# A change to a kernel

A Trainium2 kernel in raw Bass. Each change is traced through the code before it is run; then its result is given, and at the end why.

## The inputs

The reference program's inputs, by name, type and shape:

~~~text
L0_attn_x: float32 [4, 256, 256]
L0_attn_Wq: float32 [256, 256]
L0_attn_Wkv_down: float32 [64, 256]
L0_attn_Wk_up: float32 [256, 64]
L0_attn_Wv_up: float32 [256, 64]
L0_attn_Wo: float32 [256, 256]
L0_ffn_w_fc: float32 [1024, 256]
L0_ffn_w_proj: float32 [256, 1024]
~~~

## The kernel

This version passes the check below. Parts that the changes do not touch are left out, as marked.

~~~python
import concourse.bass as bass
from concourse import mybir
from contextlib import ExitStack
B, T, C, L, H, F = 4, 256, 256, 64, 16, 1024
HD = C // H
P = 128
WINDOW, SINK = 64, 4
TT_ = T // P
CC = C // P
FC = F // P
G = 4
NT = H // G
# ... lines 13 to 21 left out
def layer_kernel(nc, x, wq, wkv, wku, wvu, wo, wfc, wproj, c_idf, c_idb, c_mask0, c_mask1,
# ... lines 23 to 29 left out
    with ctx:
        def sb(name, shape, dt):
            return ctx.enter_context(nc.sbuf_tensor(name, shape, dt))
        def sem(name):
            return ctx.enter_context(nc.semaphore(name))
# ... lines 35 to 42 left out
        mov = sb("mov", [BIAS_ROWS, T], bf16)
# ... lines 44 to 81 left out
        un = sb("un", [P, 2], fp32)
# ... lines 83 to 93 left out
        xn = sb("xn", [P, TT_, C], fp32)
        xh = sb("xh", [P, TT_, C], fp16)
        xl = sb("xl", [P, TT_, C], fp16)
        xhT = sb("xhT", [P, 3, TT_, CC, P], fp16)
        xlT = sb("xlT", [P, 3, TT_, CC, P], fp16)
        lat = sb("lat", [P, T], fp16)
        latS = sb("latS", [P, H, SINK], fp16)
        QH = sb("QH", [P, 2, 2, T], fp16)
        QL = sb("QL", [P, 2, 2, T], fp16)
        KH = sb("KH", [P, 2, NT, T], fp16)
        KL = sb("KL", [P, 2, NT, T], fp16)
# ... lines 105 to 114 left out
        E = sb("E", [P, G, NT, T], fp32)
        ES = sb("ES", [2 * H * SINK, T], fp32)
        rden = sb("rden", [P, CC, T], fp32)
        y = sb("y", [P, CC, T], fp32)
        yhT = sb("yhT", [P, CC, T], fp16)
        ylT = sb("ylT", [P, CC, T], fp16)
        xres = sb("xres", [P, TT_, C], fp32)
        att = sb("att", [P, TT_, C], fp32)
# ... lines 123 to 128 stand in the diff
        hsq = sb("hsq", [P, TT_], fp32)
        squares = sb("squares", [P, TT_, F], bf16)
        veh = sb("veh", [P, TT_], fp32)
        rsh = sb("rsh", [P, TT_], fp32)
        a2 = sb("a2", [P, TT_], fp32)
        gh = sb("gh", [P, TT_, F], fp16)
        glo = sb("glo", [P, TT_, F], fp16)
# ... lines 136 to 138 left out
        aux = ctx.enter_context(nc.psum_tensor("aux", [P, 512], fp32))
        acc = ctx.enter_context(nc.psum_tensor("acc", [P, 512], fp32))
        ps_wq, ps_wkv = ring[2][:, 1, :], aux[:, T:T + CC * L]
# ... lines 142 to 146 left out
        ld_x = stage("ld_x", 16); ld_res = stage("ld_res", 16); st_out = stage("st_out", 16)
# ... lines 148 to 152 left out
        w_abs = [sem(f"w_abs{n}") for n in range(2)]; w_tot = sem("w_tot"); means = sem("means"); w_thr = sem("w_thr"); w_sign = [sem(f"w_sign{n}") for n in range(2)]; w_tern = sem("w_tern")
        dve_pro = sem("dve_pro")
        tr_x = sem("tr_x"); xh_0 = sem("xh_0"); xl_0 = sem("xl_0"); mm_lat = stage("mm_lat", 1); mm_q = stage("mm_q", 1)
        mm_k = stage("mm_k", 1); mm_v = stage("mm_v", 1)
        xh_ok = stage("xh_ok", 1); xl_ok = stage("xl_ok", 1); xT_ok = stage("xT_ok", 2 * 16)
        lath_ok = stage("lath_ok", 2); latl_ok = stage("latl_ok", 2); qh_ok = stage("qh_ok", 1); q_ok = stage("q_ok", 1)
        kh_ok = stage("kh_ok", 1); kl_ok = stage("kl_ok", 1); bdh_ok = stage("bdh_ok", 2); bdl_ok = stage("bdl_ok", 2)
        v_ok = stage("v_ok", 1); vs_ok = stage("vs_ok", 1)
        st1_ok = stage("st1_ok", TT_); var1 = stage("var1", TT_); ve1_ok = stage("ve1_ok", 1); rstd1 = stage("rstd1", 1); xn_ok = stage("xn_ok", TT_)
# ... lines 162 to 164 left out
        s2 = stage("s2", 4); s2s = stage("s2s", 1); ex = stage("ex", 4); exs = stage("exs", 1)
# ... lines 166 to 168 left out
        mean_h = stage("mean_h", 1); varh = stage("varh", TT_); row_h = stage("row_h", 2); a2_ok = stage("a2_ok", 1)
        pr = stage("pr", TT_); ffn_ok = stage("ffn_ok", TT_)
        fcT_ok = sem("fcT_ok"); prT_ok = sem("prT_ok"); sparks = sem("sparks"); last_xa = sem("last_xa"); mm_last = sem("mm_last"); last_ok = sem("last_ok"); last_out = sem("last_out")
        att_ok = stage("att_ok", 1); xa_ok = stage("xa_ok", 1); o_ok = stage("o_ok", 1)
        def wait(eng, st, b, k=None):
            s, per = st
            v = b * per + (per if k is None else k)
# ... lines 176 to 182 stand in the diff
            return [("f_q", f, 0, [(q_ok, f, 1)]), ("f_k", f, 0, [(kl_ok, f, 1)]),
                    ("f_v", f, 0, [(v_ok, f, 1), (vs_ok, f, 1), (red1s, f, 1)])]
        def maxima_slot(f, r):
            return [("f_p1", f, r, [(red1, f, r + 1)])]
        def score_slots(b, rounds):
            return [("p2", b, r, [(ex, b, r + 1)]) for r in rounds]
        def fc_slot(a, i):
            return [("fc", a, i, [(gelu, a, i + 1)])]
        ORDER = [("f_tr", 0, 0, [])] + projection_slots(0)
        for r in range(4):
            ORDER += maxima_slot(0, r)
# ... lines 194 to 206 stand in the diff
                ORDER += maxima_slot(f, 0) + maxima_slot(f, 1)
                ORDER += fc_slot(b, 0) + maxima_slot(f, 2) + maxima_slot(f, 3) + fc_slot(b, 1)
                ORDER += fc_slot(f, 0) + fc_slot(f, 1) if f == B - 1 else []
            else:
                ORDER += [("F2", b, 0, [])]
        AT = {(name, b, i): n for n, (name, b, i, _) in enumerate(ORDER)}
        def slot(name, b, i=0):
            return ring[(AT[(name, b, i)] + 2) % 3]
        block = ctx.enter_context(nc.Block())
        @block.sync
        def _(sp):
            sp.dma_start(xin[:, 0], x_v[0]).then_inc(ld_x[0], 16)
            sp.dma_start(idf[:], c_idf).then_inc(ld_id, 16)
            for w, dst, n in ((wku, wku_r, 2), (wvu, wvu_r, 3)):
                for d in range(2):
                    sp.dma_start(dst[:, :, d, :], w.rearrange("(c p) k -> p c k", p=P)).then_inc(ld_w[n], 16)
            sp.dma_start(xin[:, 1], x_v[1]).then_inc(ld_x1, 16)
            sp.dma_start(wfc_r[:], wfc.rearrange("(c p) k -> p c k", p=P)).then_inc(ld_wf, 16)
            for dst, src in ((gmask, c_gmask), (vsmask, c_vsmask), (idb, c_idb), (mask0, c_mask0),
                             (mask1, c_mask1), (msink, c_msink)):
                view = dst[:].bitcast(mybir.dt.uint16) if dst.dtype == bf16 else dst[:]
                sp.dma_start(view, src).then_inc(ld_front, 16)
            sp.dma_start(wpr_r[:], wproj.rearrange("(c p) k -> p c k", p=P)).then_inc(ld_wp, 16)
            for dst, src in ((mov, c_mov), (bias, c_bias), (vsones, c_vsones)):
                view = dst[:].bitcast(mybir.dt.uint16) if dst.dtype == bf16 else dst[:]
                sp.dma_start(view, src).then_inc(ld_const, 16)
            def rows_turned(n):
                wait(sp, mm_q, n - 3)
                wait(sp, fc, n - 3)
                for ok, src, dst in ((xh_ok, xh, xhT), (xl_ok, xl, xlT)):
                    wait(sp, ok, n - 1)
                    sp.dma_start_transpose(dst[:, n % 3].rearrange("p i c n -> p (i c) n"), flat(src)).then_inc(xT_ok[0], 16)
            def hidden_high_turned(b, i):
                wait(sp, pr, b - 1, i + 1)
                wait(sp, gh_ok, b, i + 1)
                sp.dma_start_transpose(ghT[:, i], gh[:, i, :]).then_inc(gT_ok[i][0], 16)
            def hidden_low_turned(b, i):
                wait(sp, glo_ok, b, i + 1)
                sp.dma_start_transpose(gloT[:, i], glo[:, i, :]).then_inc(gT_ok[i][0], 16)
            def first_turned():
                sp.wait_ge(w_tern, 1)
                sp.dma_start_transpose(fcT[:].rearrange("p k c n -> p (k c) n"), tern[:, 0]).then_inc(fcT_ok, 16)
            def second_turned():
                sp.wait_ge(w_tern, 1 + CC)
                sp.dma_start_transpose(prT[:].rearrange("p c k n -> p (c k) n"), tern[:, 1]).then_inc(prT_ok, 16)
            for b in range(B):
# ... lines 253 to 261 stand in the diff
                    first_turned()
                if b + 2 < B:
                    rows_turned(b + 2)
                if b == B - 1:
                    for i in range(TT_):
                        hidden_high_turned(b, i)
                        hidden_low_turned(b, i)
                wait(sp, xa_ok, b - 1)
                sp.dma_start(xres[:], x_v[b]).then_inc(ld_res[0], 16)
                if b:
                    wait(sp, o_ok, b - 1)
# ... lines 273 to 279 stand in the diff
        def _(pool):
            nc.gpsimd.memset(ones[:], 1.0).then_inc(ones_ok, 1)
            nc.gpsimd.memset(wsq[:], 0.0).then_inc(wsq_ok, 1)
            for dst, v in ((neghalf, -0.5), (BDH, 0.0), (BDL, 0.0)):
                nc.gpsimd.memset(dst[:], v).then_inc(memsets, 1)
            for part, v in ((wkT[:], 0.0), (wvT[:, 1], 0.0), (pair_ones[:, 0:3:2], 1.0), (pair_ones[:, 1], 0.0), (spark[:, 0:1], 0.0),
                            (V[:].rearrange("p b j m s d -> p (b j m) s d")[:, :, 1, :], 0.0)):
# ... lines 287 to 313 left out
            def hidden_means(b):
                wait(pool, gelu, b)
                wait(pool, varh, b - 2)
                nc.gpsimd.tensor_scalar(mhn[:, b % 2, :], hsum[:, b % 2, :], -1.0 / F, None, ALU.mult).then_inc(mean_h[0], 1)
# ... lines 318 to 327 left out
            def residual(b):
                wait(pool, ffn_ok, b)
                wait(pool, ld_res, b)
                nc.gpsimd.tensor_tensor(xff[:], ffn[:], xres[:], ALU.add).then_inc(xa_ok[0], 1)
            def result(b):
                wait(pool, xa_ok, b)
# ... lines 334 to 350 stand in the diff
                if b:
                    second_scale(b - 1)
                if b == B - 2:
                    first_scale(B - 1)
# ... lines 355 to 361 stand in the diff
            act.dma_start(wq_r[:], wq.rearrange("(c p) k -> p c k", p=P)).then_inc(ld_w[0], 16)
            act.dma_start(wkv_r[:], wkv).then_inc(ld_w[1], 16)
            act.dma_start(wo_r[:], wo.rearrange("(c p) k -> p c k", p=P)).then_inc(ld_w[4], 16)
            for n, w in enumerate((wq_r, wkv_r, wku_r, wvu_r, wo_r)):
                act.wait_ge(ld_w[n], 32 if n in (2, 3) else 16)
                if n == 0:
# ... lines 368 to 371 left out
            def next_rows(n):
                wait(act, xn_ok, n - 2)
# ... lines 374 to 402 left out
            def hidden(b, i):
# ... lines 404 to 409 left out
                nc.scalar.activation(gl[:, b % 2, i, :], flat(slot("fc", b, i)), ACT.Gelu, scale=a1[:, b % 2, i:i + 1],
                                     accum_out=hsum[:, b % 2, i:i + 1]).then_inc(gelu[0], 1)
            def hidden_squares(b, i):
                if i == 0:
                    wait(act, mean_h, b)
                    wait(act, row_h, b - 1, 1)
                wait(act, gelu, b, i + 1)
                nc.scalar.activation(squares[:, i, :], gl[:, b % 2, i, :], ACT.Square, bias=mhn[:, b % 2, i:i + 1],
                                     accum_out=hsq[:, i:i + 1]).then_inc(varh[0], 1)
            def first_rows_high():
                act.wait_ge(tr_x, 1)
                nc.scalar.activation(xhT[:, 0], slot("f_tr", 0)[:, 0, :].rearrange("p (i c n) -> p i c n", i=TT_, c=CC), ACT.Copy).then_inc(xh_0, 1)
            def rows_high(n):
                wait(act, xn_ok, n)
                wait(act, xT_ok, n - 2)
                nc.scalar.activation(xh[:], xn[:], ACT.Copy).then_inc(xh_ok[0], 1)
            def hidden_high(b, i):
                wait(act, gelu, b, i + 1)
                if b == 0:
                    act.wait_ge(means, 2)
                wait(act, gT_ok[i], b - 1)
                nc.scalar.activation(gh[:, i, :], gl[:, b % 2, i, :], ACT.Copy, scale=gam_r[:, 0:1]).then_inc(gh_ok[0], 1)
            def sink_exponentials(b):
# ... lines 433 to 436 left out
                nc.scalar.activation(ES[:], aux[:, 0:T], ACT.Exp, scale=un[:, 0:1]).then_inc(exs[0], 1)
            def exponentials(b, r):
                tp, gp = divmod(r, 2)
                wait(act, s2, b, r + 1)
                if r == 0:
                    wait(act, pv, b - 1)
                nc.scalar.activation(E[:, 2 * gp:2 * gp + 2, 2 * tp:2 * tp + 2, :].rearrange("p g t q -> p g (t q)"), slot("p2", b, r)[:],
                                     ACT.Exp, scale=un[:, 0:1]).then_inc(ex[0], 1)
            def latents_high(f):
                wait(act, mm_lat, f)
                wait(act, mm_v, f - 1)
                nc.scalar.activation(lat[:], lat_bank(f), ACT.Copy).then_inc(lath_ok[0], 1)
                nc.scalar.activation(latS[:], lat_bank(f)[:, 0:SINK].unsqueeze(1).to_broadcast([P, H, SINK]),
                                     ACT.Copy).then_inc(lath_ok[0], 1)
            def queries_high(f):
                wait(act, mm_q, f)
                wait(act, q_ok, f - 2)
                nc.scalar.activation(flat(QH[:, f % 2]), slot("f_q", f)[:, 0, :], ACT.Copy).then_inc(qh_ok[0], 1)
            def keys_high(f):
                wait(act, mm_k, f)
                wait(act, s2, f - 2)
                nc.scalar.activation(flat(KH[:, f % 2]), flat(slot("f_k", f)), ACT.Copy, scale=KV_SCALE).then_inc(kh_ok[0], 1)
            def values_moved(f):
                wait(act, mm_v, f)
                wait(act, pv, f - 2)
                nc.scalar.activation(V[:, f % 2].rearrange("p j m s d -> p (j m) s d")[:, :, 0:3:2, :], flat(slot("f_v", f))[:, 0:3 * C]
# ... lines 463 to 468 left out
            def ffn_scaled(b, i):
# ... lines 470 to 473 left out
                src = acc[:, i * C:(i + 1) * C] if b == 1 else slot("F2", b)[:, i, 0:C]
                nc.scalar.activation(ffn[:, i, :], src, ACT.Copy, scale=a2[:, i:i + 1]).then_inc(ffn_ok[0], 1)
            def attended(b):
                wait(act, mm_wo, b)
                wait(act, o_ok, b - 1)
                nc.scalar.activation(att[:], acc[:].rearrange("p (i c) -> p i c", i=TT_), ACT.Copy, scale=un[:, 1:2]).then_inc(att_ok[0], 1)
# ... lines 480 to 488 left out
            latents_high(0)
            output_weights()
            queries_high(0)
            weight_signs(0, 0, 1)
            keys_high(0)
            rows_high(1)
            weight_signs(0, 1, 2)
            values_moved(0)
# ... lines 497 to 502 stand in the diff
                if b + 2 < B:
                    next_rows(b + 2)
                if 0 < b and f < B:
                    latents_high(f)
                    queries_high(f)
                if b:
                    attended(a)
# ... lines 510 to 536 stand in the diff
                    ffn_scaled(a, 1)
                if f == B:
# ... lines 539 to 547 stand in the diff
                    hidden(b, 0)
                    attended_high(b, 1)
                    hidden_high(b, 0)
                    hidden(b, 1)
                    hidden_high(b, 1)
                    if f == B - 1:
                        hidden(f, 0)
# ... lines 555 to 559 left out
        def _(dve):
# ... lines 561 to 566 left out
            def squared_norms(k, part):
                dve.wait_ge(w_sqtot, k + 1)
                nc.vector.tensor_scalar(sq[:, part], acc[:, 0:10].rearrange("p (a c) -> p a c", a=5)[:, part, 0], LEAST, None, ALU.max).then_inc(bounds, 1)
# ... lines 570 to 572 left out
            def undo_factors():
# ... lines 574 to 577 left out
                nc.vector.tensor_scalar(un[:], rr[:], root[:, 1:2], 1.0 / (NORM * KV_SCALE), ALU.mult, ALU.mult).then_inc(undo, 1)
            def low(ev, k, lo, src, hi):
                dve.wait_ge(w_ev, ev)
                nc.vector.scalar_tensor_tensor(out=lo, in0=src, scalar=sc[0:src.shape[0], k:k + 1], in1=hi,
                                               op0=ALU.mult, op1=ALU.subtract).then_inc(w_lo, 1)
# ... lines 583 to 597 left out
            def weight_means(n):
                at = slice(n, n + 1)
                dve.wait_ge(w_tot, n + 1)
                did_pro(nc.vector.tensor_reduce(out=gsum[:, at], in_=acc[:, n * N_SUM:(n + 1) * N_SUM], axis=AX.X, op=ALU.add))
# ... lines 602 to 607 left out
                nc.vector.tensor_scalar(pthr[:, at], thr[:, at], 0.5, None, ALU.mult).then_inc(w_thr, 1)
# ... lines 609 to 613 left out
            def first_ternary():
                dve.wait_ge(w_abs[0], N_SUM)
                dve.wait_ge(w_thr, 1)
                nc.vector.scalar_tensor_tensor(out=tern[:, 0], in0=flat(wfc_r), scalar=pthr[:, 0:1], in1=signs[:, 0],
                                               op0=ALU.is_gt, op1=ALU.mult).then_inc(w_tern, 1)
            def second_ternary(c):
                dve.wait_ge(w_abs[1], N_SUM)
                dve.wait_ge(w_thr, 2)
# ... lines 622 to 624 left out
            def second_centred():
# ... lines 626 to 628 left out
                for c in range(CC):
                    nc.vector.tensor_scalar(tern[:, 1, c * F:(c + 1) * F], tern2[:, c * F:(c + 1) * F], tmean[:, c:c + 1], None,
                                            ALU.subtract).then_inc(w_tern, 1)
# ... lines 632 to 642 left out
            def row_norm(n):
                wait(dve, rstd1, n)
                wait(dve, var1, n)
                if n:
                    dve.wait_ge(tr_x, 1)
                wait(dve, xh_ok, n - 2)
                wait(dve, xl_ok, n - 2)
                for i in range(TT_):
                    nc.vector.tensor_scalar(xn[:, i, :], xin[:, n % 2, i, :], mv1[:, n % 2, i, 0:1], rs1[:, i:i + 1],
                                            ALU.subtract, ALU.mult).then_inc(xn_ok[0], 1)
            def first_rows_low():
                dve.wait_ge(xh_0, 1)
                nc.vector.tensor_tensor(xlT[:, 0], slot("f_tr", 0)[:, 0, :].rearrange("p (i c n) -> p i c n", i=TT_, c=CC), xhT[:, 0], ALU.subtract).then_inc(xl_0, 1)
            def rows_low(n):
                wait(dve, xn_ok, n)
                wait(dve, xh_ok, n - 1)
                wait(dve, xT_ok, n - 2)
                nc.vector.tensor_tensor(xl[:], xn[:], xh[:], ALU.subtract).then_inc(xl_ok[0], 1)
            def latents_low(f):
                wait(dve, lath_ok, f)
                nc.vector.tensor_tensor(lat[L:P], lat_bank(f)[L:P], lat[L:P], ALU.subtract).then_inc(latl_ok[0], 1)
                nc.vector.tensor_tensor(latS[L:P], lat_bank(f)[L:P, 0:SINK].unsqueeze(1).to_broadcast([L, H, SINK]), latS[L:P], ALU.subtract).then_inc(latl_ok[0], 1)
            def queries(f):
                wait(dve, qh_ok, f)
                nc.vector.tensor_tensor(flat(QL[:, f % 2]), slot("f_q", f)[:, 0, :], flat(QH[:, f % 2]), ALU.subtract).then_inc(q_ok[0], 1)
            def keys_low(f):
                wait(dve, kh_ok, f)
                nc.vector.scalar_tensor_tensor(out=flat(KL[:, f % 2]), in0=flat(slot("f_k", f)), scalar=KV_SCALE,
                                               in1=flat(KH[:, f % 2]), op0=ALU.mult, op1=ALU.subtract).then_inc(kl_ok[0], 1)
# ... lines 672 to 680 left out
            def sink_values(f):
                wait(dve, v_ok, f)
                wait(dve, pv, f - 1, 1)
                nc.vector.scalar_tensor_tensor(out=vs[:], in0=slot("f_v", f)[:, 1, C:C + P].rearrange("p (h d) -> p h d", d=HD), scalar=KV_SCALE,
                                               in1=vsmask[:].unsqueeze(2).to_broadcast([P, H // 2, HD]), op0=ALU.mult, op1=ALU.mult).then_inc(vs_ok[0], 1)
            def sink_row_maxima(f):
                wait(dve, v_ok, f)
                nc.vector.tensor_reduce(out=flat(smx), in_=slot("f_v", f)[:, 1, 512 - TT_ * H * SINK:512].rearrange("p (h s) -> p h s", s=SINK),
                                        axis=AX.X, op=ALU.max).then_inc(red1s[0], 1)
            def maxima(f, r):
                wait(dve, s1, f, r + 1)
                i, gp = divmod(r, 2)
                nc.vector.tensor_reduce(out=mx[:, i, 8 * gp:8 * gp + 8], in_=slot("f_p1", f, r)[:].rearrange("p a (t k) -> p (a t) k", t=NT),
                                        axis=AX.X, op=ALU.max).then_inc(red1[0], 1)
            def row_maxima(f):
# ... lines 696 to 702 left out
                nc.vector.scalar_tensor_tensor(out=mhl[:, :, 1, :], in0=mm[:], scalar=-1.0, in1=mhl[:, :, 0, :],
                                               op0=ALU.mult, op1=ALU.subtract).then_inc(m_ok[0], 1)
            def maxima_moved(b):
                wait(dve, mT, b)
                wait(dve, s2, b - 1)
                nc.vector.tensor_copy(mov[BLK:BLK + 2 * H, :], aux[BLK:BLK + 2 * H, 0:T // 2].bitcast(bf16)).then_inc(mT_ok[0], 1)
            def hidden_low(b, i):
                wait(dve, gh_ok, b, i + 1)
                wait(dve, gT_ok[i], b - 1)
                nc.vector.scalar_tensor_tensor(out=glo[:, i, :], in0=gl[:, b % 2, i, :], scalar=gam_r[:, 0:1],
                                               in1=gh[:, i, :], op0=ALU.mult, op1=ALU.subtract).then_inc(glo_ok[0], 1)
            def normalised(b, c):
                wait(dve, pv, b, c + 1)
                o = (acc, aux)[c]
                nc.vector.reciprocal(rden[:, c, :], o[:, T:2 * T]).then_inc(rden_ok[0], 1)
# ... lines 718 to 721 left out
                nc.vector.tensor_tensor(y[:, c, :], o[:, 0:T], rden[:, c, :], ALU.mult).then_inc(y_ok[0], 1)
            def attended_low(b, c):
# ... lines 724 to 726 left out
                nc.vector.tensor_tensor(ylT[:, c, :], y[:, c, :], yhT[:, c, :], ALU.subtract).then_inc(yl_ok[0], 1)
            def last_sum(b, i):
                wait(dve, pr, b, i + 1)
                wait(dve, a2_ok, b)
                wait(dve, ld_res, b)
                wait(dve, o_ok, b - 1)
                nc.vector.scalar_tensor_tensor(out=xff[:, i, :], in0=slot("F2", b)[:, i, 0:C], scalar=a2[:, i:i + 1],
# ... lines 734 to 742 stand in the diff
            row_norm(0)
            scale_factors(0, UPPER)
            row_stats(1)
            squared_norms(1, LOWER)
            down_weights_low()
            first_rows_low()
            scale_factors(1, LOWER)
            query_weights_low()
            key_weights_low()
            latents_low(0)
            value_weights_low()
            output_weights_low()
            queries(0)
            row_norm(1)
# ... lines 757 to 761 left out
            sink_row_maxima(0)
            maxima(0, 1)
            maxima(0, 2)
            maxima(0, 3)
            row_maxima(0)
            sink_keys(0, True)
# ... lines 768 to 811 stand in the diff
                    maxima(f, 1)
                    normalised(b, 1)
                    attended_low(b, 0)
                    attended_low(b, 1)
                    maxima(f, 2)
                    maxima(f, 3)
                    row_maxima(f)
                else:
                    hidden_low(b, 0)
                    hidden_low(b, 1)
# ... lines 822 to 830 left out
        def _(pe):
# ... lines 832 to 834 left out
            def take(name, b, i=0):
                n = taken[0]
                taken[0] += 1
                assert ORDER[n][:3] == (name, b, i), (ORDER[n][:3], name, b, i)
                if n >= 3:
                    for st, at, k in ORDER[n - 3][3]:
                        wait(pe, st, at, k)
                    if n == 3:
                        pe.wait_ge(xl_0, 1)
                    if n == 4:
                        pe.wait_ge(w_lo, N_LO)
                return ring[(n + 2) % 3]
            def kept_busy(n, bank):
                pe.wait_ge(ones_ok, 1)
                for _ in range(n):
                    nc.tensor.matmul(bank[:, 0:P], ones[:], ones[:], start=True, stop=True)
# ... lines 851 to 872 left out
            def weight_norms(k, part):
# ... lines 874 to 876 left out
                nc.tensor.matmul(acc[:, 2 * part.start:2 * part.stop], ones[:], flat(wsq[:, part]), start=True, stop=True).then_inc(w_sqtot, 1)
            def weight_totals(n):
                pe.wait_ge(w_abs[n], N_SUM)
                pe.wait_ge(bounds, 2)
                if n:
                    pe.wait_ge(w_thr, n)
                nc.tensor.matmul(acc[:, n * N_SUM:(n + 1) * N_SUM], ones[:], wsum[:, n, :], start=True, stop=True).then_inc(w_tot, 1)
            def transposed_rows():
                s = take("f_tr", 0)
                for i in range(TT_):
                    wait(pe, xn_ok, 0, i + 1)
                    for c in range(CC):
                        last = nc.tensor.transpose(s[:, 0, i * C + c * P:i * C + (c + 1) * P], xn[:, i, c * P:(c + 1) * P], idf[:])
                last.then_inc(tr_x, 1)
            def latents(f):
                if f == 0:
                    pe.wait_ge(xh_0, 1)
# ... lines 894 to 902 stand in the diff
                                                start=(n == 0 and c == 0), stop=(n == 2 and c == CC - 1))
                last.then_inc(mm_lat[0], 1)
            def q_products(f, tiles=(0, 1)):
                if f == 0:
                    pe.wait_ge(w_ev, 2)
                s = take("f_q", f) if 0 in tiles else slot("f_q", f)
                for u in tiles:
                    for n, (x_half, w_half) in enumerate(((0, 0), (1, 0), (0, 1))):
                        if f == 0 and u == 0 and w_half:
                            pe.wait_ge(w_lo, 3)
                        for c in range(CC):
                            last = nc.tensor.matmul(s[:, 0, u * T:(u + 1) * T].rearrange("p (i n) -> p i n", i=TT_),
                                                    wqT[:, w_half, c, u * P:(u + 1) * P], (xhT, xlT)[x_half][:, f % 3, :, c, :],
                                                    start=(n == 0 and c == 0), stop=(n == 2 and c == CC - 1), skip_group_check=True)
                if 1 in tiles:
                    last.then_inc(mm_q[0], 1)
            def k_products(f):
                wait(pe, lath_ok, f)
                wait(pe, latl_ok, f)
                if f == 0:
                    pe.wait_ge(w_lo, N_K)
                    pe.wait_ge(memsets, N_SET)
                s = take("f_k", f)
                for t in range(NT):
                    if f == 0 and t == 2:
                        pe.wait_ge(w_lo, N_V)
                    for w_half in range(2):
                        last = nc.tensor.matmul(s[:, t // 2, (t % 2) * T:(t % 2 + 1) * T],
                                                wkT[:, w_half, t % 2, t // 2 * G:t // 2 * G + G].rearrange("p g e d -> p (g e d)"), lat[:],
                                                start=(w_half == 0), stop=(w_half == 1), skip_group_check=True)
                last.then_inc(mm_k[0], 1)
            def v_products(f):
                s = take("f_v", f)
                for j in range(3):
                    for w_half in range(2):
                        last = nc.tensor.matmul(s[:, j // 2, (j % 2) * C:(j % 2 + 1) * C], lat[:, BLK * j:BLK * j + P],
# ... lines 939 to 955 left out
            def window_maxima(f, r):
# ... lines 957 to 959 left out
                s = take("f_p1", f, r)
# ... lines 961 to 971 left out
            def window_maxima_paired(f, i):
                pair = []
                for r in (2 * i, 2 * i + 1):
                    s = take("f_p1", f, r)
# ... lines 976 to 985 left out
            def fc_tile(b, i):
                pe.wait_ge(fcT_ok, 16)
                s = take("fc", b, i)
# ... lines 989 to 993 left out
            def maxima_transposed(b):
                wait(pe, m_ok, b)
                wait(pe, y_ok, b - 1)
                if b == 0:
                    wait(pe, latl_ok, 0)
                for i in range(TT_):
                    last = nc.tensor.transpose(aux[BLK:BLK + 2 * H, 0:T // 2].bitcast(bf16)[:, i * P:(i + 1) * P],
                                               mhl[:, i].rearrange("p a h -> p (a h)"), idb[:])
                last.then_inc(mT[0], 1)
            def sink_scores(b):
# ... lines 1004 to 1009 left out
                for d in range(2):
                    nc.tensor.matmul(aux[d * n:(d + 1) * n, 0:T], bias[:, 2 * H, 0:n], mov[:], start=True, stop=False, skip_group_check=True)
                for u in range(2):
                    for K, q in ((BDH, QH), (BDH, QL), (BDL, QH)):
                        for d in range(2):
                            last = nc.tensor.matmul(aux[d * n:(d + 1) * n, 0:T], K[:, u, :], q[:, b % 2, u, :], start=False,
                                                    stop=(u == 1 and K is BDL), skip_group_check=True)
                last.then_inc(s2s[0], 1)
            def window_scores_paired(b, tp):
                pair = []
                for gp in range(2):
                    s = take("p2", b, 2 * tp + gp)
                    pair.append(s)
                    for j in range(2):
                        for a in range(2):
                            hm = NT * (2 * gp + a) + 2 * tp + j
                            nc.tensor.matmul(s[:, a, T * j:T * j + BLK], bias[:, hm, :], mov[:, 0:BLK],
                                             start=(j == 0), stop=False, skip_group_check=True)
                            nc.tensor.matmul(s[:, a, T * j + BLK:T * j + T], bias[:, H + hm, :], mov[:, BLK:T],
                                             start=False, stop=False, skip_group_check=True)
                for j in range(2):
                    t = 2 * tp + j
                    for q0, n, k0 in ((0, P, 0), (P, BLK, BLK), (P + BLK, BLK, P)):
                        for K, q in ((KH, QH), (KH, QL), (KL, QH)):
                            for g in range(G):
                                last = nc.tensor.matmul(pair[g // 2][:, g % 2, T * j + q0:T * j + q0 + n], K[32 * g:32 * g + 32, b % 2, t, k0:k0 + P],
                                                        q[32 * g:32 * g + 32, b % 2, t // 2, q0:q0 + n], start=False, stop=True, skip_group_check=True)
                last.then_inc(s2[0], 2)
            def second_product(b, i, o):
                wait(pe, gT_ok[i], b)
                pe.wait_ge(prT_ok, 16)
                if b == 1 and i == 0:
                    wait(pe, att_ok, b)
                for k in range(FC):
                    for src in (ghT, gloT):
                        last = nc.tensor.matmul(o.rearrange("p (c n) -> p c n", n=P), src[:, i, k, :], prT[:, :, k, :],
                                                start=((i == 0 or b != 1) and k == 0 and src is ghT),
                                                stop=(k == FC - 1 and src is gloT), skip_group_check=True)
                last.then_inc(pr[0], 1)
            def values(b, c):
                n = H * SINK
                wait(pe, ex, b, 2 * c + 2)
                if c == 0:
                    wait(pe, vs_ok, b)
                    wait(pe, v_ok, b)
                    wait(pe, exs, b)
                    wait(pe, att_ok, b - 1)
                    if b == 2:
                        wait(pe, ffn_ok, 1)
                    if b + 1 < B:
                        wait(pe, latl_ok, b + 1)
                    for part, w in enumerate((vs, vsones)):
                        for d, o in enumerate((acc, aux)):
                            nc.tensor.matmul(o[:, part * T:(part + 1) * T], w[d * n:(d + 1) * n].rearrange("p h d -> p (h d)"), ES[d * n:(d + 1) * n],
                                             start=(part == 0), stop=False, skip_group_check=True)
                for s in range(2):
                    for q0, m, j in ((0, P, 0), (P, BLK, 1), (P + BLK, BLK, 2)):
                        for part in range(2):
                            for k in range(4):
                                t, g = 2 * c + s, k
                                w = pair_ones[:, s:s + 2, :] if part else V[:, b % 2, j, 4 * c + k, s:s + 2, :]
                                last = nc.tensor.matmul((acc, aux)[c][32 * k:32 * k + 32, part * T + q0:part * T + q0 + m], w.rearrange("p a d -> p (a d)"),
                                                        E[:, g, t, q0:q0 + m], start=False, stop=True, skip_group_check=True)
                last.then_inc(pv[0], 1)
            def output_product(b):
                wait(pe, yh_ok, b)
                wait(pe, yl_ok, b)
                for j in range(TT_):
                    for n, (y_half, w_half) in enumerate(HALVES):
                        for c in range(CC):
                            last = nc.tensor.matmul(acc[:, j * C:(j + 1) * C], (yhT, ylT)[y_half][:, c, j * P:(j + 1) * P], woT[:, w_half, c, :],
                                                    start=(n == 0 and c == 0), stop=(n == 2 and c == CC - 1), skip_group_check=True)
                last.then_inc(mm_wo[0], 1)
            def last_output_product(b):
                for c in range(CC):
# ... lines 1085 to 1088 left out
                    for j, o in enumerate((aux, acc)):
# ... lines 1090 to 1094 left out
            kept_busy(8, ring[0][:, 0, :])
# ... lines 1096 to 1098 left out
            output_weights_in()
            kept_busy(2, ring[0][:, 0, :])
            latents(0)
            q_products(0)
            k_products(0)
            v_products(0)
            for r in range(4):
# ... lines 1106 to 1140 stand in the diff
                        bank = take("F2", 0)
                        for i in range(TT_):
                            second_product(0, i, bank[:, i, 0:C])
                    v_products(f)
                    window_maxima_paired(f, 0)
                    values(b, 1)
                    fc_tile(b, 0)
                    window_maxima_paired(f, 1)
                    fc_tile(b, 1)
                    if f == B - 1:
# ... lines 1151 to 1153 left out
                else:
                    values(b, 0)
                    values(b, 1)
                    last_bank = take("F2", b)
                    for i in range(TT_):
                        second_product(b, i, last_bank[:, i, 0:C])
                    last_output_product(b)
def shape_constants():
# ... lines 1162 to 1167 left out
    q, j = np.arange(T)[:, None], np.arange(T)[None, :]
# ... lines 1169 to 1186 left out
    mov = np.zeros((BIAS_ROWS, T), np.float32)
    mov[0:BLK] = np.tile(np.eye(BLK), (1, T // BLK))
    mov[BLK + 2 * H:] = (sink != 0).T
# ... lines 1190 to 1199 left out
def kernel(**inputs):
# ... lines 1201 to 1209 left out
    args.append(nc.dram_tensor("out_0", (B, T, C), mybir.dt.float32, kind="ExternalOutput").ap())
# ... lines 1211 to 1213 left out
~~~

## The check

Each version is built for the chip and then run in the instruction-level simulator with its race detector on. The run must end, and the outputs must be finite and agree with the reference within bounds. A version can fail by a data race, a semaphore race, a deadlock, NaN or inf, wrong values, a read of memory that it has not written, or a refusal by the build. The simulator fills memory that was never written with NaN and refuses most reads of bytes that still belong to an earlier tile.

## Change 1, to the kernel above

~~~diff
--- before.py
+++ after.py
@@ -123,6 +123,7 @@
         ffn = sb("ffn", [P, TT_, C], fp32)
         xff = sb("xff", [P, TT_, C], fp32)
         ob = sb("ob", [P, TT_, C], fp32)
+        last_ob = sb("last_ob", [P, TT_, C], fp32)
         gl = sb("gl", [P, 2, TT_, F], fp32)
         hsum = sb("hsum", [P, 2, TT_], fp32)
         mhn = sb("mhn", [P, 2, TT_], fp32)
@@ -176,7 +177,7 @@
             if v > 0:
                 eng.wait_ge(s, v)
         def lat_bank(f):
-            return slot("lat", f)[:, 0, 0:T] if f > 1 else aux[:, 0:T]
+            return slot("lat", f)[:, 0, 0:T] if f else aux[:, 0:T]
         x_v = x.rearrange("b (i p) c -> b p i c", p=P)
         out_v = out.rearrange("b (i p) c -> b p i c", p=P)
         def projection_slots(f):
@@ -194,13 +195,10 @@
         for b in range(B):
             f, a = b + 1, b - 1
             second = [("F2", a, 0, [(ffn_ok, a, TT_)])]
-            if 0 < b and f < B:
+            if f < B:
                 q_slot, k_slot, v_slot = projection_slots(f)
                 ORDER += [("lat", f, 0, [(latl_ok, f, 2)]), q_slot] + score_slots(b, (0, 1)) + [k_slot] + score_slots(b, (2, 3))
                 ORDER += (second if b == 1 else []) + [v_slot]
-            elif b == 0:
-                q_slot, *other_slots = projection_slots(f)
-                ORDER += score_slots(b, (0, 1)) + [q_slot] + score_slots(b, (2, 3)) + other_slots
             else:
                 ORDER += score_slots(b, (0, 1)) + second + score_slots(b, (2, 3))
             if f < B:
@@ -253,9 +251,9 @@
                 if b:
                     hidden_high_turned(b - 1, 0)
                     hidden_high_turned(b - 1, 1)
+                    hidden_low_turned(b - 1, 0)
                     if b == 1:
                         second_turned()
-                    hidden_low_turned(b - 1, 0)
                     hidden_low_turned(b - 1, 1)
                 else:
                     rows_turned(1)
@@ -273,7 +271,7 @@
                     sp.dma_start(out_v[b - 1], ob[:]).then_inc(st_out[0], 16)
             for i in range(TT_):
                 sp.wait_ge(last_ok, i + 1)
-                sp.dma_start(out_v[B - 1][:, i, :], ob[:, i, :]).then_inc(last_out, 16)
+                sp.dma_start(out_v[B - 1][:, i, :], last_ob[:, i, :]).then_inc(last_out, 16)
             wait(sp, st_out, B - 2)
             sp.wait_ge(last_out, 16 * TT_)
         @block.gpsimd
@@ -334,17 +332,24 @@
                 wait(pool, att_ok, b)
                 wait(pool, st_out, b - 1)
                 nc.gpsimd.tensor_tensor(ob[:], att[:], xff[:], ALU.add).then_inc(o_ok[0], 1)
+            def second_rows_low():
+                wait(pool, xn_ok, 1)
+                wait(pool, xh_ok, 0)
+                nc.gpsimd.tensor_tensor(xl[:], xn[:], xh[:], ALU.subtract).then_inc(xl_ok[0], 1)
             row_factor(0)
             norms(0, UPPER)
             norms(1, LOWER)
             second_row_factor(0)
             row_factor(1)
             second_row_factor(1)
+            second_rows_low()
             for b in range(B):
                 if b + 1 < B:
                     first_scale(b)
                 if b:
                     hidden_means(b - 1)
+                if b == B - 1:
+                    hidden_means(b)
                 if b + 2 < B:
                     row_factor(b + 2)
                     second_row_factor(b + 2)
@@ -355,7 +360,6 @@
                 if b:
                     residual(b - 1)
                     result(b - 1)
-            hidden_means(B - 1)
             second_scale(B - 1)
         @block.scalar
         def _(act):
@@ -497,6 +501,8 @@
             weight_signs(0, 2, 4)
             weight_magnitudes(0)
             weight_signs(1, 0, 4)
+            latents_high(1)
+            queries_high(1)
             weight_magnitudes(1)
             for b in range(B):
                 f, a = b + 1, b - 1
@@ -510,27 +516,21 @@
                     table_ahead(a, ACT.Exp)
                 sink_exponentials(b)
                 if f == B:
+                    hidden_high(b, 0)
+                    hidden_high(b, 1)
+                exponentials(b, 0)
+                exponentials(b, 1)
+                if f < B:
+                    keys_high(f)
+                if b:
                     hidden_squares(a, 0)
                     hidden_squares(a, 1)
-                exponentials(b, 0)
-                if b == 0:
-                    latents_high(1)
-                exponentials(b, 1)
-                if b == 0:
-                    queries_high(1)
-                elif f < B:
-                    keys_high(f)
-                    hidden_squares(a, 0)
-                    hidden_squares(a, 1)
-                else:
-                    hidden_high(b, 0)
-                    hidden_high(b, 1)
                 if b == 2:
                     ffn_scaled(a, 0)
                     ffn_scaled(a, 1)
                 exponentials(b, 2)
                 exponentials(b, 3)
-                if b == 1:
+                if b + 2 < B:
                     rows_high(b + 2)
                 if b == 1 or f == B:
                     ffn_scaled(a, 0)
@@ -539,9 +539,6 @@
                     hidden_squares(b, 0)
                     hidden_squares(b, 1)
                 if f < B:
-                    if b == 0:
-                        keys_high(1)
-                        rows_high(2)
                     values_moved(f)
                     table_ahead(b, ACT.Gelu)
                     attended_high(b, 0)
@@ -734,9 +731,8 @@
                                                in1=xres[:, i, :], op0=ALU.mult, op1=ALU.add).then_inc(last_xa, 1)
             def last_result(b, i):
                 dve.wait_ge(mm_last, i + 1)
-                wait(dve, st_out, b - 1)
                 dve.wait_ge(last_xa, TT_)
-                nc.vector.scalar_tensor_tensor(out=ob[:, i, :], in0=(aux, acc)[i][:, 0:C], scalar=un[:, 1:2],
+                nc.vector.scalar_tensor_tensor(out=last_ob[:, i, :], in0=(aux, acc)[i][:, 0:C], scalar=un[:, 1:2],
                                                in1=xff[:, i, :], op0=ALU.mult, op1=ALU.add).then_inc(last_ok, 1)
             row_stats(0)
             squared_norms(0, UPPER)
@@ -768,44 +764,40 @@
             dve.wait_ge(ld_const, N_CONST)
             for b in range(B):
                 f, a = b + 1, b - 1
+                if b:
+                    hidden_low(a, 0)
                 if f == B:
-                    hidden_low(a, 0)
                     hidden_low(a, 1)
                 maxima_moved(b)
                 if b == 0:
-                    rows_low(1)
                     undo_factors()
+                    latents_low(1)
                     weight_means(0)
+                    queries(1)
                     first_ternary()
                     weight_means(1)
                     row_stats(2)
-                    latents_low(1)
-                    queries(1)
-                    row_norm(2)
                 elif b == 1:
                     latents_low(2)
                     queries(2)
                     second_ternary(0)
                     second_ternary(1)
                     second_centred()
-                    hidden_low(0, 0)
                     hidden_low(0, 1)
                     row_stats(3)
                 elif b == 2:
                     latents_low(3)
+                    hidden_low(1, 1)
                     queries(3)
-                    hidden_low(1, 0)
-                    hidden_low(1, 1)
                 if f < B:
                     sink_keys(f, False)
                     keys_low(f)
                     sink_keys(f, True)
-                    if b == 0:
-                        rows_low(2)
-                    if b == 1:
-                        row_norm(3)
-                        rows_low(3)
+                    if b + 2 < B:
+                        row_norm(b + 2)
                     normalised(b, 0)
+                    if b + 2 < B:
+                        rows_low(b + 2)
                     sink_values(f)
                     sink_row_maxima(f)
                     maxima(f, 0)
@@ -894,9 +886,7 @@
                     pe.wait_ge(xl_0, 1)
                     pe.wait_ge(w_lo, 2)
                 wait(pe, xT_ok, f - 1)
-                if f == 1:
-                    wait(pe, exs, 0)
-                o = take("lat", f)[:, 0, 0:T] if f > 1 else aux[:, 0:T]
+                o = take("lat", f)[:, 0, 0:T] if f else aux[:, 0:T]
                 for n, (x_half, w_half) in enumerate(HALVES):
                     for c in range(CC):
                         last = nc.tensor.matmul(o.rearrange("p (i n) -> p i n", i=TT_), wkvT[:, w_half, c].rearrange("p d l -> p (d l)"), (xhT, xlT)[x_half][:, f % 3, :, c, :],
@@ -1106,35 +1096,28 @@
                 window_maxima(0, r)
                 kept_busy(2, aux)
             weight_totals(0)
-            kept_busy(4, aux)
             for b in range(B):
                 f, a = b + 1, b - 1
-                if 0 < b and f < B:
+                if f < B:
                     latents(f)
                     q_products(f, (0,))
                 maxima_transposed(b)
-                if 0 < b and f < B:
+                if f < B:
                     q_products(f, (1,))
                 sink_scores(b)
+                window_scores_paired(b, 0)
                 if b == 0:
-                    window_scores_paired(0, 0)
                     weight_totals(1)
-                    latents(1)
-                    q_products(1)
-                    window_scores_paired(0, 1)
-                    k_products(1)
-                else:
-                    window_scores_paired(b, 0)
-                    if f < B:
-                        k_products(f)
-                    if b == 2:
-                        second_product(1, 0, acc[:, 0:C])
-                        second_product(1, 1, acc[:, C:2 * C])
-                    if f == B:
-                        bank = take("F2", a)
-                        for i in range(TT_):
-                            second_product(a, i, bank[:, i, 0:C])
-                    window_scores_paired(b, 1)
+                if f < B:
+                    k_products(f)
+                if b == 2:
+                    second_product(1, 0, acc[:, 0:C])
+                    second_product(1, 1, acc[:, C:2 * C])
+                if f == B:
+                    bank = take("F2", a)
+                    for i in range(TT_):
+                        second_product(a, i, bank[:, i, 0:C])
+                window_scores_paired(b, 1)
                 if f < B:
                     values(b, 0)
                     if b == 1:
~~~

### Trace

1. Hunks in order.
- `last_ob` added in SBUF, [128, 2, 256] fp32.
- `lat_bank(1)` moves from `aux` to ring slot ("lat", 1).
- `ORDER`: b=0 takes the general form lat, f_q, p2 0-1, f_k, p2 2-3, f_v.
- SP: `hidden_low_turned(b-1, 0)` goes before `second_turned()`; final stores read `last_ob`.
- Pool: new `second_rows_low` (writes `xl`, increments `xl_ok`); `hidden_means(3)` moves ahead of `second_scale(2)`.
- ACT: `latents_high(1)`, `queries_high(1)` go before `weight_magnitudes(1)`; `keys_high(1)`, `rows_high(2)`, `hidden_high(3, ·)`, `hidden_squares(2, ·)` move.
- DVE: `last_result` writes `last_ob`, drops the `st_out` wait; `rows_low(1)` removed; `latents_low(1)`, `queries(1)`, `row_norm`, `rows_low`, `hidden_low` move.
- PE `latents`: the `exs` wait for f=1 removed; output goes to a ring slot.
- PE loop: `kept_busy(4, aux)` removed; b=0 follows the general order, `weight_totals(1)` after `window_scores_paired(0, 0)`.

2. `last_ob`. It adds 2 × 256 × 4 = 2048 bytes per partition; the total cannot be formed from the printed lines. `last_result(3, i)` writes `last_ob[:, i, :]` and increments `last_ok`; SP has `sp.wait_ge(last_ok, i + 1)` before the read. The dropped `st_out` wait protected `ob` against the store of batch 2, and `last_result` no longer touches `ob`.

3. `second_rows_low`. All three operands are SBUF, which GpSimd may access. `xn` for rows 1: `wait(pool, xn_ok, 1)` is value 4, reached by `row_norm(1)`. `xh`: `wait(pool, xh_ok, 0)` is value 1, from `rows_high(1)`. Could the next writers overtake these reads? `row_norm(2)` has `wait(dve, xl_ok, n - 2)`, value 1, before rewriting `xn`. `rows_high(2)` waits `xn_ok` 6, hence follows it. `xl_ok` now has two incrementing engines: DVE's `rows_low(2)` has `wait(dve, xT_ok, n - 2)`, value 32, and those transposes waited `xl_ok` 1. Value 1 can therefore only be Pool's increment.

4. Ring positions. n=0 f_tr, 1 f_q0, 2 f_k0, 3 f_v0, 4-7 f_p1, 8 lat1, 9 f_q1, 10-11 p2(0,0-1), 12 f_k1, 13-14 p2(0,2-3), 15 f_v1. `take` waits for the readers of n-3: n=8 `red1` 2, n=9 `red1` 3, n=10 `red1` 4, n=11 `latl_ok` 4, n=12 `q_ok` 2, n=13 `ex` 1, n=14 `ex` 2, n=15 `kl_ok` 2. PE takes in this order: `latents(1)`, `q_products(1, (0,))`, `window_scores_paired(0, 0)`, `k_products(1)`, `window_scores_paired(0, 1)`, `v_products(1)`, so the assert holds. b=1 keeps "F2" before f_v; b=3 is unchanged. The `exs` wait guarded `aux`, which `latents(1)` has left.

5. Does b=0 deadlock? `latents(1)` waits `xT_ok` 32 from `rows_turned(1)`, which needs steps 3's increments only. ACT `latents_high(1)` waits `mm_lat` 2; PE's earlier `weight_totals(0)` needs `w_abs[0]`, and `weight_magnitudes(0)` stands before `latents_high(1)` (its body is left out). DVE: `maxima_moved(0)` needs `mT` 1, `latents_low(1)` needs `lath_ok` 4, `queries(1)` needs `qh_ok` 2, which follows `mm_q` 2 from `q_products(1, (1,))`. `weight_means(1)` needs `w_tot` 2; `weight_totals(1)` needs `w_thr` 1, `w_abs[1]` after `queries_high(1)`, and the take at n=11, all produced earlier. `rows_high(2)` needs `row_norm(2)`, behind `keys_low(1)`, behind `keys_high(1)`, which ACT issues first. Among printed waits the chain resolves; the waits of `sink_scores` and `sink_keys` are left out.

6. `acc` at b=0. Accesses: `weight_totals(0)` writes, `weight_means(0)` reads `acc[:, 0:N_SUM]`, `weight_totals(1)` writes after `pe.wait_ge(w_thr, n)`, `weight_means(1)` reads `in_=acc[:, n * N_SUM:(n + 1) * N_SUM]`, then `values(0, 0)` writes `o[:, part * T:(part + 1) * T]` for `o` = `acc`, columns 0 to 511 on all partitions. What orders that write after the second read?

In the passing version the DVE order was `weight_means(1)`, `row_stats(2)`, `latents_low(1)`, `queries(1)`. So `wait(pe, latl_ok, b + 1)` in `values`, value 4, came from instructions behind `weight_means(1)`.

The new order is `latents_low(1)`, `weight_means(0)`, `queries(1)`, `first_ternary()`, `weight_means(1)`. The PE waits between `weight_totals(1)` and the first matmul of `values(0, 0)`:
- `lath_ok` 4 and `latl_ok` 4 in `k_products(1)`: both producers precede `weight_means(0)`.
- `q_ok` 2 at n=12: `queries(1)` precedes `weight_means(1)`.
- `ex` 1, `ex` 2, `exs` 1: ACT. Its printed waits up to `exponentials(0, 1)` are `mm_lat`, `mm_v`, `mm_q`, `xn_ok` 2 and `s2`. The waits of `sink_exponentials` are left out; the DVE product it reads, `un`, comes from `undo_factors()`, before `weight_means(1)`.
- `vs_ok` 1, `v_ok` 1: from the prologue.
- `att_ok` for b=-1: v = 0, skipped by `if v > 0`.

The first PE wait on a DVE increment behind `weight_means(1)` is `kl_ok` 2 at n=15, in `v_products(1)`, which is issued after `values(0, 0)`. `w_thr` 2 is waited only by DVE's `second_ternary`. The Trainium skill, "PSUM — Partial Sum Buffer", states that two engines on one bank and quadrant at once collide and must be kept apart by a semaphore. The `tensor_reduce` read and the matmul write cover the same bytes of `acc` with no printed semaphore between them: an unordered write after read.

7. `aux` at b=0. `maxima_transposed(0)` waits `latl_ok` 2, after the last reader of the batch-0 latents. `values(0, 0)` writes `aux` after `exs` 1. With `latents(1)` gone from `aux`, no further reader remains between those two.

8. `lat` and `latS`. `latents_high(1)` keeps `wait(act, mm_v, f - 1)`, value 1, carried by the last matmul of `v_products(0)`. The Trainium skill, "TensorE: Matmul & The Clock Gate", states that matmuls complete in program order, so this covers `k_products(0)` too.

9. Hidden path. `hidden_low(0, 0)` at the top of b=1 waits `gh_ok` 1, given in ACT's b=0 tail. `glo_ok` still counts (a,0), (a,1) in order for a = 0, 1, 2. On SP, `hidden_low_turned(0, 0)` waits `glo_ok` 1, now produced before `second_centred`, so `second_turned()` behind it is reachable. At b=3 `hidden_high(3, i)` waits `gT_ok[i]` for batch 2, fed by `hidden_low(2, ·)` at the top of DVE's b=3.

10. `hidden_means(3)`. It waits `gelu` 8, from the fc tiles of batch 3 in b=2, and `varh` 4, the last readers of `mhn[:, 1]`. Neither depends on `second_scale(2)`. `mean_h` counts 3 then 4 in batch order. `hidden_squares(2, ·)` follows `exponentials(3, 1)`, whose scores precede the F2 take, and `ffn_scaled(2, ·)` comes later on ACT, so `a2` arrives in time.

11. Weighing. Steps 2 to 5 and 7 to 10 close on quoted waits, and no semaphore ambiguity or cycle appears among the printed lines. Step 6 stays open on every schedule, since the missing order is structural: moving `latents_low(1)` and `queries(1)` ahead of `weight_means(1)` took away the order between DVE's read of `acc` and the first write of `values(0, 0)`. It lies in batch 0, before any output is formed. The race detector is expected to report a data race on `acc`.

Verdict before the run: it fails with a data race (chance of passing: 10 in 100).

### Result

The version failed with a data race.

~~~text
PsumBankConflict: PSUM bank conflict (core 0): PE WRITE(acc) and the earlier DVE READ(acc) both use PSUM bank 7, partitions 0-31, and nothing orders them: the earlier instruction is DVE instruction #56 and engine PE is only synchronized with DVE instructions through #54.
Prior Instruction I-679 : DVE TensorReduce wait:S[w_tot]>=2 out=[dt.float32@gsum_set+1:[[2, 128], [1, 1]]] in=[dt.float32@acc_set+1:[[512, 128], [1, 1]]] op=AluOpType.add axis=AxisListType.X  update:S[dve_pro]++1
Current Instruction I-1358 :  PE Matmult wait:S[latl_ok]>=4 out=[dt.float32@acc_set:[[512, 128], [1, 256]]] in=[dt.float32@ES_set:[[256, 64], [1, 256]], dt.float32@vs_set:[[128, 64], [1, 128]]] start_tensor_calc=True stop_tensor_calc=False tile_size=(64, 128) tile_position=(0, 0) 
~~~

## Trying a fix

Step 6 found this: DVE #56, I-679, is the `tensor_reduce` of `weight_means(1)`; PE I-1358, first matmul of `values(0, 0)`, holds `latl_ok` 4 but knows DVE only through #54. `w_thr` 2, raised behind that read, supplies the order and keeps the new DVE order.

~~~diff
--- before.py
+++ after.py
@@ -1045,4 +1045,6 @@
                     wait(pe, exs, b)
                     wait(pe, att_ok, b - 1)
+                    if b == 0:
+                        pe.wait_ge(w_thr, 2)
                     if b == 2:
                         wait(pe, ffn_ok, 1)
~~~

The second `w_thr` increment follows the `acc` read in `weight_means(1)`, so both `acc` and `aux` writes of `values(0, 0)` come later. No cycle shows: `weight_totals(1)` is already issued, and DVE's preceding waits need only earlier PE and ACT work. The count ends at 2, and no space is added. The remaining risk is a second fault, hidden by this one, among the moved instructions or left-out bodies. Chance of passing: 84 in 100.

The patched version passed the check.

The run confirms that PE's wait for `w_thr` 2 closes the reported conflict and that the new orders build and end; it was not run on a chip. It cures the fault, giving up overlap of `values(0, 0)` with the threshold arithmetic behind the read. The forecast's "need only earlier PE and ACT work" is false: `dve.wait_ge(w_thr, 1)` waits for DVE's own increment, and the waits of `undo_factors` are left out.

## Why change 1 failed

The deciding rule is in the Trainium skill, "PSUM — Partial Sum Buffer": two engines on one bank and quadrant must be kept apart by a semaphore. Before the change PE's waits for `latl_ok` 4, first in `k_products(1)` and again as `wait(pe, latl_ok, b + 1)` in `values(0, 0)`, did this unnamed work, because `latents_low(1)` stood behind `weight_means(1)` on DVE. On a chip an overlap would give a collision error and wrong read data, and an early matmul would overwrite the total (not run).

The trace in hindsight. Step 6 decided it: it named the read, the write and the protection lost when `latents_low(1)` moved up, and it found that PE had no wait for `w_thr` 2. Its claim "`w_thr` 2 is waited only by DVE's `second_ternary`" holds for the printed waits of the failing version: `first_ternary` and `weight_totals(1)` wait for value 1. Its list of ACT's printed waits up to `exponentials(0, 1)` leaves out those for `ld_w`, `tr_x` 1 in `first_rows_high`, `mm_k` 1 in `keys_high(0)` and `xn_ok` 4 in `rows_high(1)`; the first three are raised by DMAs and PE, and `row_norm(1)`, which gives the last, stands before `weight_means(1)` on DVE, so the conclusion holds. Step 6 rested on the left-out waits of `sink_exponentials`; the message settles that they give PE no order after the read. Step 5 rested on the left-out waits of `sink_scores` and `sink_keys`; the patched version ends with the same order. Step 7 passed over a reader: `maxima_moved(0)` reads `aux` between `maxima_transposed(0)` and `values(0, 0)`. It stands before `latents_low(1)` on DVE, so `latl_ok` 4 orders it before the write of `values(0, 0)`. No second fault showed in the patched version.

To carry over. When instructions are reordered on one engine's queue in raw Bass, list for each PSUM bank and quadrant shared by two engines the wait that orders the next writer after the last reader, and check that the awaited increment still comes from that reader or from an instruction ordered after it. A wait named for another buffer may be the one doing this work.
